# A change to a kernel

A Trainium2 kernel in Tile. Each change is traced through the code before it is run; then its result is given, and at the end why.

## The inputs

From the reference program:

~~~python
kernel_name = 'mk_gnn_preln_d4_gnn_r16_9c8155'
~~~

The reference program's inputs, by name, type and shape:

~~~text
x: float32 [3125, 64]
src: int32 [100000]
dst: int32 [100000]
edge_attr_64: float32 [100000, 64]
L0_gnn_W: float32 [8, 64, 64]
L0_gnn_a: float32 [8, 128, 1]
L0_gnn_merge_kernel: float32 [512, 64]
L1_gnn_w1_l: float32 [64, 64]
L1_gnn_b1: float32 [64]
L1_gnn_w1_r: float32 [64, 64]
L1_gnn_w2_l: float32 [64, 64]
L1_gnn_b2: float32 [64]
L1_gnn_w2_r: float32 [64, 64]
L2_gnn_W: float32 [64, 128]
L2_gnn_b: float32 [64]
L3_gnn_W_att: float32 [64, 512]
L3_gnn_att_src: float32 [8, 64]
L3_gnn_att_dst: float32 [8, 64]
L3_gnn_bias_att: float32 [64]
L3_gnn_W1: float32 [64, 128]
L3_gnn_b1: float32 [128]
L3_gnn_W2: float32 [128, 64]
L3_gnn_b2: float32 [64]
L3_gnn_ln1_g: float32 [64]
L3_gnn_ln1_b: float32 [64]
L3_gnn_ln2_g: float32 [64]
L3_gnn_ln2_b: float32 [64]
~~~

## The kernel

This version passes the check below. Parts that the changes do not touch are left out, as marked.

~~~python
from contextlib import ExitStack, contextmanager
import concourse.bass as bass
import concourse.tile as tile
from concourse import mybir
F32 = mybir.dt.float32
BF = mybir.dt.bfloat16
F8 = mybir.dt.float8e4
I16 = mybir.dt.int16
I32 = mybir.dt.int32
AF = mybir.ActivationFunctionType
ALU = mybir.AluOpType
AX = mybir.AxisListType
PSUM = bass.MemoryType.PSUM
DRAM = bass.MemoryType.DRAM
N, E, D, H = 3125, 100000, 64, 8
P = 128
NB = 25
NP = NB * P
# ... lines 19 to 24 left out
def rows(t):
    return t.rearrange("(b p) f -> p b f", p=P)
def bcast_row(ap, n):
    return bass.AP(tensor=ap.tensor, offset=ap.offset, ap=[[0, P], [1, n]])
class Nodes:
# ... lines 30 to 32 left out
    def scope(self, bufs=2):
# ... lines 34 to 39 left out
        nc.gpsimd.iota(io, pattern=[[1, P]], base=0, channel_multiplier=-1)
        self.ident = pool.tile([P, P], F32, name="ident")
# ... lines 42 to 54 left out
        asd = self.work.tile([H, 2 * D], F32, name="asd")
# ... lines 56 to 62 left out
        W0, a0, M0, W3, asd, L2 = self.raw
# ... lines 64 to 68 left out
        self.V0d = pool.tile([P, H, D], F32, name="v0d")
        self.U0 = pool.tile([D, 2 * H], F32, name="u0")
        self.U3 = pool.tile([D, 2 * H], F32, name="u3")
        def heads(Wt, av, U, V):
            pa = self.psum.tile([D, 2, H], F32, name="ta")
# ... lines 74 to 80 left out
            WT = self.work.tile([D, H, D], F32, name="WT")
            nc.scalar.copy(WT, pt)
            pu = self.psum.tile([D, 2, H], F32, name="ta")
# ... lines 84 to 90 left out
            pd = self.psum.tile([P, H, D], F32, name="ta")
# ... lines 92 to 111 left out
        pl = self.psum.tile([P, D], F32, name="ta")
# ... lines 113 to 116 left out
        pl2 = self.psum.tile([D, D], F32, name="ta")
# ... lines 118 to 126 left out
        for nm in ("g1b1", "g1b2", "L2b", "bias_att", "b2", "ln1_g", "ln1_b", "ln2_g", "ln2_b"):
# ... lines 128 to 132 left out
    def ln(self, out, X, relu=False, g=None, b=None):
        nc = self.nc
        s = self.work.tile([P, NB], F32, name="ln_s")
        nc.vector.tensor_reduce(s, X, axis=AX.X, op=ALU.add)
# ... lines 137 to 141 left out
        nc.vector.tensor_reduce(v, q, axis=AX.X, op=ALU.add)
        nc.scalar.activation(v, v, AF.Sqrt, bias=self.eps, scale=1.0 / D)
# ... lines 144 to 153 left out
        for b0 in range(0, NB, 4):
            n = min(4, NB - b0)
            p = self.psum.tile([f, 4, P], F32, name="ta")
# ... lines 157 to 163 left out
        for b0 in range(0, blocks, step):
# ... lines 165 to 171 left out
    def scores(self, h, U, name):
        hT = self.transposed(h, D, "hT")
        asd = self.pool.tile([P, NB, 2 * H], F32, name=name)
        self.linear([(hT, U)], 2 * H, lambda b0, b1, p: self.nc.vector.tensor_copy(asd[:, b0:b1, :], p))
        return asd
    def sage(self, out, A, S, bias, relu, resid=None):
# ... lines 178 to 190 left out
    def heads_out(self, p, agg, WS):
        nc = self.nc
        pt = self.psum.tile([P, 4, P], F32, name="ta")
# ... lines 194 to 199 left out
    def ffn(self, X, h, ao, pool=None):
# ... lines 201 to 206 left out
        for c in range(0, NP, 512):
            n = min(512, NP - c)
            p = self.psum.tile([P, 512], F32, name="ta")
            nc.tensor.matmul(p[:, :n], self.F1, xT[:, c:c + n], start=True, stop=True)
            nc.scalar.activation(fT[:, c:c + n], p[:, :n], AF.Relu, bias=self.b1)
        def evac(b0, b1, p):
            r = self.rowv["b2"][:, None, :].to_broadcast([P, b1 - b0, D])
            nc.vector.tensor_tensor(ao[:, b0:b1, :], p, r, ALU.add)
# ... lines 215 to 218 left out
class General:
    def __init__(self, tc, nodes, ins, out, ctx):
        self.tc, self.nc, self.nd, self.ins, self.out = tc, tc.nc, nodes, ins, out
        nc = self.nc
        self.pool = ctx.enter_context(tc.tile_pool(name="g_pool", bufs=1))
# ... lines 224 to 229 stand in the diff
        self.iop = self.pool.tile([P, 1], F32, name="g_iop")
    def ids(self, key, t, f32=False):
        nc = self.nc
        k = self.work.tile([P, TJ], I32, name="g_i" + key)
        nc.sync.dma_start(k, self.ins[key][:, bass.ds(t, TJ)])
        if not f32:
            return k
        kf = self.work.tile([P, TJ], F32, name="g_f" + key)
        nc.vector.tensor_copy(kf, k)
        return kf
    def erow(self, t):
        return self.attE[:, bass.ds(t, TJ), :]
    def gather(self, out, tab, idx):
        self.nc.gpsimd.indirect_dma_start(out=out, out_offset=None, in_=tab,
                                          in_offset=bass.IndirectOffsetOnAxis(ap=idx, axis=0))
    def aggregate(self, tab, gkey, okey, att, width, done):
        nc, tc, work = self.nc, self.tc, self.work
        nc.gpsimd.iota(self.iob, pattern=[[1, P]], base=0, channel_multiplier=0,
                       allow_small_or_imprecise_dtypes=True)
        with tc.For_i(0, NP, P) as b:
# ... lines 250 to 252 left out
            with tc.For_i(0, NT, TJ) as t:
# ... lines 254 to 262 left out
                for j in range(TJ):
                    g = work.tile([P, D], F32, name="g_g", bufs=4)
                    self.gather(g, tab, gi[:, j:j + 1])
                    oh = work.tile([P, P], F32, name="g_oh")
# ... lines 267 to 291 left out
        nc, work = self.nc, self.work
# ... lines 293 to 318 left out
        nc, work = self.nc, self.work
        nc.gpsimd.iota(self.iop, pattern=[[0, 1]], base=0, channel_multiplier=1,
                       allow_small_or_imprecise_dtypes=True)
# ... lines 322 to 341 left out
        nc, nd, dr, pool, work = self.nc, self.nd, self.dr, self.pool, self.work
        X = pool.tile([P, NB, D], F32, name="g_X")
        h = pool.tile([P, NB, D], F32, name="g_h")
        A = pool.tile([P, NB, P], F32, name="g_A")
        O = pool.tile([P, NB, D], F32, name="g_O")
# ... lines 347 to 353 left out
        nd.ln(h, X, relu=True)
# ... lines 355 to 378 left out
        nd.ln(h, X, relu=True)
# ... lines 380 to 386 left out
        for S, bias, last in ((nd.S1, "g1b1", False), (nd.S2, "g1b2", True)):
# ... lines 388 to 395 left out
        nd.ln(h, X, relu=True)
# ... lines 397 to 401 left out
        nd.ln(h, X, relu=True)
        to_dram(h)
        asd = nd.scores(h, nd.U3, "g_asd")
# ... lines 405 to 449 left out
CW = 16
WIN = NP // CW
WT = 5
# ... lines 453 to 455 left out
NS = 3136
HALVES = ((0, 384, 768, 1152, 1536), (1536, 1920, 2304, 2688, NS))
F16 = mybir.dt.float16
class Fast:
    def __init__(self, tc, nodes, ins, out, pool, dbg=None):
        self.tc, self.nc, self.nd, self.ins, self.out, self.pool = tc, tc.nc, nodes, ins, out, pool
# ... lines 462 to 465 left out
    def flag(self):
        self.nflag += 1
        return self.flags[:, self.nflag - 1:self.nflag]
    def iota(self, pool, shape, dt, name, pattern, base=0, mult=0):
        t = pool.tile(shape, dt, name=name)
        self.nc.gpsimd.iota(t, pattern=pattern, base=base, channel_multiplier=mult,
                            allow_small_or_imprecise_dtypes=True)
        return t
    def gather(self, out, tab, idx):
        self.nc.gpsimd.indirect_dma_start(out=out, out_offset=None, in_=tab,
                                          in_offset=bass.IndirectOffsetOnAxis(ap=idx, axis=0))
    def consts(self):
        nc, pool = self.nc, self.pool
        self.iota16 = self.iota(pool, [P, 512], I16, "iota16", [[1, 512]])
        self.iop = self.iota(pool, [P, 1], F32, "iop", [[0, 1]], mult=1)
# ... lines 481 to 489 stand in the diff
    def first_edge(self, work, dn, nb):
        nc = self.nc
        cnt = work.tile([P, nb], F32, name="fe_c")
        scr = work.tile([P, NT], F32, name="fe_s")
        for i in range(nb):
            nc.vector.tensor_scalar(scr, self.frow, dn[:, i:i + 1], None, ALU.is_lt, ALU.add,
                                    accum_out=cnt[:, i:i + 1])
        k = work.tile([P, nb], F32, name="fe_k")
        nc.vector.tensor_scalar(k, cnt, -1.0, 0.0, ALU.add, ALU.max)
        ki = work.tile([P, nb], I32, name="fe_ki")
        nc.vector.tensor_copy(ki, k)
        r = work.tile([P, nb], F32, name="fe_r")
        for i in range(nb):
            g = work.tile([P, P], I32, name="fe_g", bufs=2)
# ... lines 504 to 506 left out
            nc.vector.tensor_scalar(scr[:, :P], gf, dn[:, i:i + 1], None, ALU.is_lt, ALU.add,
                                    accum_out=r[:, i:i + 1])
        nc.vector.scalar_tensor_tensor(r, k, float(P), r, ALU.mult, ALU.add)
        return r
    def setup(self, work, psum):
# ... lines 512 to 521 left out
        lo = work.tile([P, NT + 8], I32, name="lo_a")
# ... lines 523 to 525 left out
        hi = work.tile([P, NT + 8], I32, name="lo_a")
# ... lines 527 to 530 left out
        ones = work.tile([P, P], F32, name="ones")
        nc.vector.memset(ones, 1.0)
        pr = psum.tile([P, 2, P], F32, name="cb")
# ... lines 534 to 545 left out
        nc.vector.tensor_scalar(dif, dif, float(CAP), None, ALU.is_gt, ALU.max, accum_out=self.flag())
# ... lines 547 to 552 left out
        nc.vector.tensor_reduce(self.flag(), self.frow, axis=AX.X, op=ALU.max)
    def late_setup(self, work, pool):
# ... lines 555 to 559 left out
        dn = self.iota(work, [P, NB], F32, "dn", [[P, NB]], mult=1)
# ... lines 561 to 569 left out
        base = self.frow.rearrange("p (c j) -> p c j", j=K)[:, :, 0:1].to_broadcast([P, CH, K])
        nc.vector.tensor_tensor(self.lrel.rearrange("p (c j) -> p c j", j=K),
                                self.drel.rearrange("p (c j) -> p c j", j=K), base, ALU.subtract)
        nc.vector.tensor_scalar(bad, self.lrel, 31.0, None, ALU.is_gt, ALU.max, accum_out=self.flag())
        nc.gpsimd.iota(bad, pattern=[[CW, CH], [0, K]], base=-SLACK, channel_multiplier=0,
                       allow_small_or_imprecise_dtypes=True)
        nc.vector.tensor_tensor(self.drel, self.drel, bad, ALU.subtract)
        nc.vector.tensor_scalar(bad, self.drel, 0.0, None, ALU.is_lt, ALU.max, accum_out=self.flag())
        nc.vector.tensor_scalar(bad, self.drel, 63.0, None, ALU.is_gt, ALU.max, accum_out=self.flag())
# ... lines 579 to 596 left out
        pl = work.tile([P, 1], I32, name="pl")
        nc.gpsimd.iota(pl, pattern=[[0, 1]], base=0, channel_multiplier=1)
        nc.vector.tensor_scalar(pl, pl, 31, None, ALU.bitwise_and)
        nc.vector.tensor_tensor(bi, bi, pl.to_broadcast([P, CH // 4]), ALU.add)
        nc.vector.tensor_scalar(bi, bi, P - 1, None, ALU.bitwise_and)
        self.row2 = pool.tile([P, CH // 4], F32, name="row2")
        nc.vector.tensor_copy(self.row2, bi)
    def count_fetch(self, b):
        nw = P // CW
        ed = self.cw.tile([P, nw, WT, 2], F32, name="ed", bufs=3)
        for i in range(nw):
            self.gather(ed[:, i].rearrange("p a b -> p (a b)"), self.lkD,
                        self.widx[:, b * nw + i:b * nw + i + 1])
        return ed
    def count_window(self, ed, key, st, i):
# ... lines 612 to 623 stand in the diff
            nc.tensor.matmul(pc.rearrange("p d h -> p (d h)"), ol[:, k, :], ky, start=k == 0, stop=k == WT - 1)
# ... lines 625 to 631 stand in the diff
            for q in range(n):
                nc.tensor.transpose(pt[:, q, :], st[:, h0 + q, :], self.identb)
            m = min(n * P, NS - h0 * P)
# ... lines 635 to 648 stand in the diff
            small = ctx.enter_context(tc.tile_pool(name="l0_small", bufs=1))
# ... lines 650 to 661 stand in the diff
                with tc.tile_pool(name="s_work", bufs=1) as sw:
                    self.setup(sw, psum)
                eds = {b: self.count_fetch(b) for b in range(2)}
                nd.load_weights()
                nd.ln(h, X, relu=True)
                hT = nd.transposed(h, D, "hT")
# ... lines 668 to 696 stand in the diff
                n = s1 - s0
# ... lines 698 to 773 stand in the diff
            st, post, W = {}, {}, {}
            for b in range(NB + 2):
                if b < NB:
                    if b + 2 < NB:
                        eds[b + 2] = self.count_fetch(b + 2)
                    ed = eds.pop(b)
                    key = self.cw.tile([P, nw, WT], F32, name="key", bufs=2)
                    nc.vector.scalar_tensor_tensor(key, ed[:, :, :, 1], float(NB * P * b),
                                                   self.woff.to_broadcast([P, nw, WT]), ALU.subtract, ALU.subtract)
                    st[b] = self.cw.tile([P, NB, P], BF, name="st", bufs=2)
                if 0 <= b - 1 < NB:
                    post[b - 1] = self.count_post(b - 1, st.pop(b - 1))
                for i in range(nw):
                    if b < NB:
# ... lines 788 to 793 stand in the diff
                            gain(u, b - 3, W[u])
                        W[u] = weigh(u, b - 2)
            for u in range(2):
# ... lines 797 to 823 stand in the diff
        xp = pool.tile([P, NB, 3 * D + 1], BF, name=name)
        r = pool.tile([P, NB, D], F32, name=name + "_r")
        nc.vector.memset(xp[:, :, 3 * D:], 1.0)
        nc.scalar.copy(xp[:, :, :D], h)
        nc.vector.tensor_tensor(r, h, xp[:, :, :D], ALU.subtract)
        nc.scalar.copy(xp[:, :, D:2 * D], r)
        nc.vector.tensor_tensor(r, r, xp[:, :, D:2 * D], ALU.subtract)
        nc.scalar.copy(xp[:, :, 2 * D:3 * D], r)
        return xp
    def layer1(self, X, h, late):
        tc, nc, nd = self.tc, self.nc, self.nd
        with ExitStack() as ctx:
            pool = ctx.enter_context(tc.tile_pool(name="l1_pool", bufs=1))
            psum = ctx.enter_context(tc.tile_pool(name="l1_psum", bufs=2, space=PSUM))
# ... lines 838 to 848 left out
            for last, (S, bias) in enumerate(((nd.S1, "g1b1"), (nd.S2, "g1b2"))):
                xp = self.parts(pool, h, "xp")
                nc.gpsimd.tensor_copy(A[:, :, D:], h)
                for b0 in range(0, NB, 2):
                    m = min(2, NB - b0)
                    if b0 == 8 and not last:
                        with tc.tile_pool(name="ls_work", bufs=1) as lw:
# ... lines 856 to 876 left out
    def layer2(self, X, h):
        tc, nc, nd = self.tc, self.nc, self.nd
        G = 4 * K
        HC = 1600
        with ExitStack() as ctx:
# ... lines 882 to 895 left out
            with tc.tile_pool(name="l2_psum", bufs=1, space=PSUM) as psum, \
                    tc.tile_pool(name="l2_work", bufs=4) as work:
# ... lines 898 to 958 left out
                p = nd.psum.tile([P, D], F32, name="ta")
# ... lines 960 to 964 left out
        tc, nc, nd = self.tc, self.nc, self.nd
        F = D + H
# ... lines 967 to 1069 left out
            def finish(b):
                ag = AG.pop(b)
                sl = work.tile([P, 2, 260], F32, name="sl", bufs=1)
                rd = work.tile([P, 2, 4], F32, name="rd3")
                for k in range(H):
                    s, q = divmod(k, 4)
                    nc.scalar.activation(sl[:, s, q * D:(q + 1) * D], h[:, b, :], AF.Copy,
                                         scale=selfa[:, b, k:k + 1])
                nc.scalar.copy(sl[:, :, 256:], selfa[:, b, :].rearrange("p (s q) -> p s q", s=2))
                nc.vector.tensor_tensor(ag, ag, sl, ALU.add)
                nc.vector.tensor_scalar(rd, ag[:, :, 256:], 1e-16, None, ALU.add)
                nc.vector.reciprocal(rd, rd)
                av = work.tile([P, H, D], F32, name="av", bufs=1)
                for k in range(H):
                    s, q = divmod(k, 4)
                    nc.scalar.activation(av[:, k, :], ag[:, s, q * D:(q + 1) * D], AF.Copy,
                                         scale=rd[:, s, q:q + 1])
                pt = psum.tile([P, 4, P], F32, name="l3pt")
                ak = av.rearrange("p (k hh) f -> p k (hh f)", hh=2)
                for k in range(4):
                    nc.tensor.transpose(pt[:, k, :], ak[:, k, :], nd.ident)
                aT = work.tile([P, 4, P], F32, name="aT3", bufs=1)
                nc.scalar.copy(aT, pt)
                po = psum.tile([P, D], F32, name="l3pt")
                for k in range(4):
                    nc.tensor.matmul(po, aT[:, k, :], nd.WS3[:, k, :], start=k == 0, stop=k == 3)
                nc.vector.scalar_tensor_tensor(ao[:, b, :], po, 1.0 / H, nd.rowv["bias_att"], ALU.mult, ALU.add)
# ... lines 1097 to 1157 left out
    def run(self):
        tc, nc, nd, pool = self.tc, self.nc, self.nd, self.pool
        self.opool = ()
        self.l2pe = set(range(1, 49, 3))
        self.dr = tc.tile_pool(name="f_dram", bufs=1, space=DRAM)
# ... lines 1163 to 1169 stand in the diff
            X = pool.tile([P, NB, D], F32, name="X")
            h = pool.tile([P, NB, D], F32, name="h")
            self.deg = pool.tile([P, NB], F32, name="deg")
            self.rdeg = pool.tile([P, NB], F32, name="rdeg")
            self.woff = self.iota(pool, [P, P // CW, 1], F32, "woff", [[CW * NB, P // CW], [0, 1]])
            nc.sync.dma_start(X, rows(self.ins["x"]))
            nd.basics()
            self.consts()
            def show(k):
                if k in self.dbg:
                    nc.sync.dma_start(rows(self.dbg[k]), X)
            self.layer0(X, h)
            with tc.tile_pool(name="late", bufs=1) as late:
# ... lines 1183 to 1191 left out
def build(tc, ins, out, dbg=None):
    nc = tc.nc
    with tc.tile_pool(name="n_pool", bufs=1) as pool:
        nd = Nodes(tc, ins, pool)
        fired = pool.tile([1, 1], I32, name="fired")
        with tc.tile_pool(name="f_pool", bufs=1) as fp:
            fast = Fast(tc, nd, ins, out, fp, dbg)
            fast.run()
            with tc.tile_pool(name="fl_psum", bufs=1, space=PSUM) as ps:
# ... lines 1201 to 1228 left out
    dst = np.concatenate([np.asarray(inputs["dst"]), (N + pad // 32).astype(np.int32)])
# ... lines 1230 to 1252 left out
~~~

## The check

Each version is built for the chip and then run in the instruction-level simulator with its race detector on. The run must end, and the outputs must be finite and agree with the reference within bounds. A version can fail by a data race, a semaphore race, a deadlock, NaN or inf, wrong values, a read of memory that it has not written, or a refusal by the build. The simulator fills memory that was never written with NaN and refuses most reads of bytes that still belong to an earlier tile. Tile gives a tile its slot at its first write; tiles of one tag take their slots in the order in which the code first writes them, while other ready work may be reordered; a deadlock over slots is found when the kernel is built.

## Change 1, to the kernel above

~~~diff
--- before.py
+++ after.py
@@ -224,6 +224,7 @@
         self.work = ctx.enter_context(tc.tile_pool(name="g_work", bufs=2))
         self.dr = ctx.enter_context(tc.tile_pool(name="g_dram", bufs=1, space=DRAM))
         self.psum = ctx.enter_context(tc.tile_pool(name="g_psum", bufs=1, space=PSUM))
+        nodes.pool = self.pool
         self.zero = self.pool.tile([P, 512], F32, name="g_zero")
         nc.vector.memset(self.zero, 0.0)
         self.iob = self.pool.tile([P, P], F32, name="g_iob")
@@ -481,9 +482,8 @@
         self.identb = pool.tile([P, P], BF, name="identb")
         nc.vector.tensor_copy(self.identb, self.nd.ident)
         self.iotab = self.iota(pool, [P, P], BF, "iotab", [[1, P]])
-        self.iota32 = self.iota(pool, [P, D], F32, "iota32", [[1, D]])
-        self.m16 = pool.tile([P, 1], F32, name="m16")
-        nc.vector.memset(self.m16, -16.0)
+        self.iota32w = self.iota(pool, [P, P], F32, "iota32", [[1, P]])
+        self.iota32 = self.iota32w[:, :D]
         self.sel = pool.tile([P, 4], F32, name="sel")
         s4 = self.iota(pool, [P, 4], F32, "s4", [[32, 4]])
         nc.vector.tensor_scalar(self.sel, s4, self.iop, None, ALU.is_equal)
@@ -612,12 +612,9 @@
         nc, work = self.nc, self.cw
         pc = self.cpsum.tile([P, CW, NB], F32, name="cb")
         ol = work.tile([P, WT, P], BF, name="ol", bufs=3)
-        if i in self.opool:
-            for k in range(WT):
-                nc.gpsimd.tensor_scalar(ol[:, k, :], self.iotab, ed[:, i, k, 0:1], None, ALU.is_equal)
-        else:
-            nc.vector.tensor_tensor(ol, self.iotab[:, None, :].to_broadcast([P, WT, P]),
-                                    ed[:, i, :, 0:1].to_broadcast([P, WT, P]), ALU.is_equal)
+        eng = nc.gpsimd if i in self.opool else nc.vector
+        eng.tensor_tensor(ol, self.iotab[:, None, :].to_broadcast([P, WT, P]),
+                          ed[:, i, :, 0:1].to_broadcast([P, WT, P]), ALU.is_equal)
         for k in range(WT):
             ky = work.tile([P, CW * NB], BF, name="ky", bufs=5)
             nc.vector.tensor_scalar(ky, self.iota16[:, :CW * NB], key[:, i, k:k + 1], None, ALU.is_equal)
@@ -625,7 +622,6 @@
         nc.scalar.copy(st[:, :, i * CW:(i + 1) * CW], pc.rearrange("p d h -> p h d"))
     def count_post(self, b, st):
         nc = self.nc
-        s8 = self.cw.tile([P, NB, P], F8, name="s8", bufs=1)
         for k, h0 in enumerate(range(0, NB, 8)):
             n = min(8, NB - h0)
             pt = self.cpsum.tile([P, 8, P], BF, name="tr")
@@ -635,14 +631,215 @@
             nc.scalar.activation(self.CT[:, b, h0 * P:h0 * P + m], pt.rearrange("p a b -> p (a b)")[:, :m],
                                  AF.Copy, saturate=False)
             yield
-            sv = st[:, h0:h0 + n, :].rearrange("p h d -> p (h d)")
-            dv = s8[:, h0:h0 + n, :].rearrange("p h d -> p (h d)")
-            nc.scalar.activation(dv, sv, AF.Relu, bias=self.m16, accum_out=self.mult[:, 4 * b + k:4 * b + k + 1],
-                                 saturate=False)
-            nc.scalar.activation(dv, sv, AF.Copy, saturate=False)
-            if k == 3:
-                nc.sync.dma_start(self.CD[b], s8.rearrange("p h d -> p (h d)"))
+            if k == 0:
+                s8 = self.cw.tile([P, NB, P], F8, name="s8", bufs=1).rearrange("p h d -> p (h d)")
+                nc.vector.tensor_scalar(s8, st.rearrange("p h d -> p (h d)"), 0.0, None, ALU.max, ALU.max,
+                                        accum_out=self.mult[:, b:b + 1], saturate=False)
+                nc.sync.dma_start(self.CD[b], s8)
             yield
+        nc.sync.dma_start(self.CTD[b * P:(b + 1) * P, :], self.CT[:, b, :])
+    def clip_lists(self, asd, pool, work, psum):
+        nc = self.nc
+        s2 = work.tile([P, 2, 2 * H], F32, name="cl_s")
+        sq = work.tile([P, NB, 2 * H], F32, name="ab0")
+        nc.scalar.activation(sq, asd, AF.Square)
+        for i, t in enumerate((asd, sq)):
+            nc.vector.tensor_reduce(s2[:, i, :], t.rearrange("p b k -> p k b"), axis=AX.X, op=ALU.add)
+        one = work.tile([P, P], F32, name="cl_1")
+        nc.vector.memset(one, 1.0)
+        ps = psum.tile([P, 4 * H], F32, name="ta")
+        nc.tensor.matmul(ps, one, s2.rearrange("p a k -> p (a k)"), start=True, stop=True)
+        nc.vector.tensor_scalar(s2.rearrange("p a k -> p (a k)"), ps, 1.0 / NP, None, ALU.mult)
+        m, v = s2[:, 0, :], s2[:, 1, :]
+        q = work.tile([P, 2 * H], F32, name="cl_v")
+        nc.vector.tensor_tensor(q, m, m, ALU.mult)
+        nc.vector.tensor_tensor(v, v, q, ALU.subtract)
+        nc.vector.tensor_scalar(v, v, 0.0, None, ALU.max)
+        nc.scalar.activation(v, v, AF.Sqrt)
+        thr = pool.tile([P, 2 * H], F32, name="cl_thr")
+        g = work.tile([P, H], F32, name="cl_g")
+        nc.vector.tensor_tensor(g, v[:, :H], v[:, H:], ALU.add)
+        nc.vector.tensor_scalar(g, g, 1e-30, None, ALU.max)
+        nc.vector.reciprocal(g, g)
+        nc.vector.tensor_tensor(g, g, v[:, :H], ALU.mult)
+        t = q[:, :H]
+        nc.vector.tensor_tensor(t, m[:, :H], m[:, H:], ALU.add)
+        nc.vector.tensor_scalar(t, t, -1.0, 2.0, ALU.mult, ALU.add)
+        nc.vector.tensor_tensor(t, t, g, ALU.mult)
+        nc.vector.tensor_tensor(thr[:, :H], t, m[:, :H], ALU.add)
+        nc.vector.tensor_scalar(thr[:, H:], thr[:, :H], -1.0, 2.0, ALU.mult, ALU.add)
+        self.thrD = thr[:, H:]
+        cnt = work.tile([P, 2], F32, name="cl_n")
+        pay = work.tile([P, 2, 8, 2], F32, name="cl_p")
+        nc.vector.tensor_copy(pay[:, :, :, 1], self.iop[:, :, None].to_broadcast([P, 2, 8]))
+        nc.vector.tensor_tensor(sq, asd, thr[:, None, :].to_broadcast([P, NB, 2 * H]), ALU.is_gt)
+        key = work.tile([P, 2, NB, H], F32, name="cl_k")
+        for i in range(2):
+            k = sq[:, :, i * H:i * H + H]
+            nc.vector.tensor_reduce(cnt[:, i:i + 1], k, axis=AX.XY, op=ALU.add)
+            nc.vector.tensor_tensor(key[:, i], k, self.iota16[:, 1:1 + NB * H].rearrange("p (b k) -> p b k", k=H),
+                                    ALU.mult)
+            c8 = work.tile([P, 8], F32, name="cl_8", bufs=2)
+            nc.vector.max(c8, key[:, i].rearrange("p b k -> p (b k)"))
+            nc.vector.tensor_copy(pay[:, i, :, 0], c8)
+        f = self.flag()
+        nc.vector.tensor_reduce(f, cnt, axis=AX.X, op=ALU.max)
+        nc.vector.tensor_scalar(f, f, 8.0, None, ALU.is_gt)
+        tri = work.tile([P, P], F32, name="cl_1")
+        nc.vector.tensor_scalar(tri, self.iota32w, self.iop, None, ALU.is_gt)
+        pb = psum.tile([P, 2], F32, name="ta")
+        nc.tensor.matmul(pb, tri, cnt, start=True, stop=True)
+        rank = work.tile([P, 2, 8], F32, name="cl_r")
+        nc.vector.tensor_tensor(rank, self.iota32w[:, None, :8].to_broadcast([P, 2, 8]),
+                                pb[:, :, None].to_broadcast([P, 2, 8]), ALU.add)
+        end = work.tile([P, 2], F32, name="cl_e")
+        nc.vector.tensor_tensor(end, pb, cnt, ALU.add)
+        f = self.flag()
+        nc.vector.tensor_reduce(f, end, axis=AX.X, op=ALU.max)
+        nc.vector.tensor_scalar(f, f, float(P), None, ALU.is_gt)
+        nz = work.tile([P, 2, 8], F32, name="cl_z")
+        nc.vector.tensor_scalar(nz, pay[:, :, :, 0], 0.0, None, ALU.is_gt)
+        nc.vector.tensor_scalar(rank, rank, 1.0, None, ALU.add)
+        nc.vector.tensor_tensor(rank, rank, nz, ALU.mult)
+        nc.vector.tensor_scalar(rank, rank, -1.0, None, ALU.add)
+        pl = psum.tile([P, 2, 2], F32, name="ta")
+        for i in range(2):
+            oh = work.tile([P, 8, P], F32, name="cl_oh")
+            nc.vector.tensor_tensor(oh, self.iota32w[:, None, :].to_broadcast([P, 8, P]),
+                                    rank[:, i, :, None].to_broadcast([P, 8, P]), ALU.is_equal)
+            for r in range(8):
+                nc.tensor.matmul(pl[:, i, :], oh[:, r, :], pay[:, i, r, :], start=r == 0, stop=r == 7)
+        res = work.tile([P, 2, 2], F32, name="cl_q2")
+        nc.vector.tensor_copy(res, pl)
+        valid = work.tile([P, 2], F32, name="cl_ok")
+        nc.vector.tensor_scalar(valid, res[:, :, 0], 0.0, None, ALU.is_gt)
+        ints = pool.tile([P, 5, 2], I32, name="cl_i")
+        fl = work.tile([P, 2], F32, name="cl_f")
+        nc.vector.tensor_scalar(fl, res[:, :, 0], -1.0, 0.0, ALU.add, ALU.max)
+        col, b, k, p, node = [ints[:, i, :] for i in range(5)]
+        nc.vector.tensor_copy(col, fl)
+        nc.vector.tensor_copy(p, res[:, :, 1])
+        nc.vector.tensor_scalar(b, col, 3, None, ALU.logical_shift_right)
+        nc.vector.tensor_scalar(k, col, H - 1, None, ALU.bitwise_and)
+        nc.vector.scalar_tensor_tensor(node, b, P, p, ALU.mult, ALU.add)
+        self.clnode = node
+        self.clnf = pool.tile([P, 2], F32, name="cl_nf")
+        nc.vector.tensor_copy(self.clnf, node)
+        kf = work.tile([P, 2], F32, name="cl_kf")
+        nc.vector.tensor_copy(kf, k)
+        nc.vector.tensor_scalar(kf, kf, 1.0, None, ALU.add)
+        nc.vector.tensor_tensor(kf, kf, valid, ALU.mult)
+        nc.vector.tensor_scalar(kf, kf, -1.0, None, ALU.add)
+        self.clsel = pool.tile([P, 2, H], F32, name="cl_sel")
+        nc.vector.tensor_tensor(self.clsel, self.iota32w[:, None, :H].to_broadcast([P, 2, H]),
+                                kf[:, :, None].to_broadcast([P, 2, H]), ALU.is_equal)
+        g5 = work.tile([P, 2, 5], I32, name="cl_5")
+        nc.gpsimd.iota(g5, pattern=[[-5 * H, 2], [1, 5]], base=5 * H, channel_multiplier=0)
+        self.clrow = pool.tile([P, 2, 5], I32, name="cl_row")
+        nc.vector.scalar_tensor_tensor(self.clrow, k[:, :, None].to_broadcast([P, 2, 5]), 5, g5, ALU.mult, ALU.add)
+        g25 = work.tile([P, NB], I32, name="cl_25")
+        nc.gpsimd.iota(g25, pattern=[[NP, NB]], base=0, channel_multiplier=0)
+        nc.vector.scalar_tensor_tensor(p[:, 0:1], p[:, 0:1], NB, b[:, 0:1], ALU.mult, ALU.add)
+        self.clcnt = pool.tile([P, NB], I32, name="cl_cnt")
+        nc.vector.tensor_tensor(self.clcnt, g25, p[:, 0:1].to_broadcast([P, NB]), ALU.add)
+    def clip_sums(self, h, work, psum):
+        nc = self.nc
+        CG = 5 * P
+        cD = self.cw.tile([P, NB, P], F8, name="s8", bufs=1).rearrange("p h d -> p (h d)")[:, :NS]
+        self.gather(cD.bitcast(I32), self.CTD[:, :].bitcast(I32), self.clnode[:, 1:2])
+        self.clx = work.tile([P, D], F32, name="cl_x", bufs=1)
+        self.gather(self.clx, self.hD, self.clnode[:, 1:2])
+        aS = work.tile([P, 2, 2 * H], F32, name="cl_a", bufs=1)
+        for i in range(2):
+            self.gather(aS[:, i, :], self.asdD, self.clnode[:, i:i + 1])
+        yield
+        ev = work.tile([P, 8], F32, name="cl_ev", bufs=1)
+        a2 = work.tile([P, 3, H], F32, name="cl_a2", bufs=1)
+        nc.vector.tensor_tensor(a2[:, 0, :], aS[:, 0, :H], self.clsel[:, 0, :], ALU.mult)
+        nc.vector.tensor_tensor(a2[:, 1, :], aS[:, 1, H:], self.clsel[:, 1, :], ALU.mult)
+        nc.vector.tensor_tensor(a2[:, 2, :], self.thrD, self.clsel[:, 0, :], ALU.mult)
+        nc.vector.tensor_reduce(ev[:, 0:3], a2, axis=AX.X, op=ALU.add)
+        nc.vector.memset(ev[:, 3:4], 2.0)
+        as_, ad_, thr, two, nF, RS, nB = [ev[:, i:i + 1] for i in range(7)]
+        nc.scalar.activation(nF, as_, AF.Exp, scale=0.8)
+        nc.scalar.activation(RS, as_, AF.Exp, scale=-0.2, bias=two)
+        nc.scalar.activation(nB, ad_, AF.Exp)
+        nc.vector.tensor_scalar(nF, nF, -1.0, None, ALU.mult)
+        nc.vector.tensor_scalar(nB, nB, -1.0, None, ALU.mult)
+        tab = self.asTD.rearrange("k (g c) -> (k g) c", c=CG)
+        u = [self.cw.tile([P, 1600], F32, name="st", bufs=2) for _ in range(2)]
+        self.clu = u
+        def scores(i, g):
+            r = work.tile([P, CG], F32, name="w", bufs=4)
+            self.gather(r, tab, self.clrow[:, i, g:g + 1])
+            return r
+        for g in range(5):
+            r = scores(1, g)
+            F = work.tile([P, CG], F32, name="w", bufs=4)
+            nc.scalar.activation(F, r, AF.Exp, scale=0.8)
+            nc.scalar.activation(r, r, AF.Exp, scale=-0.2, bias=two)
+            nc.vector.scalar_tensor_tensor(F, F, nB, r, ALU.mult, ALU.add)
+            for k in range(2):
+                lo, hi = max(g * CG, HALVES[k][0]), min((g + 1) * CG, HALVES[k][-1])
+                if lo < hi:
+                    nc.vector.scalar_tensor_tensor(u[k][:, lo - HALVES[k][0]:hi - HALVES[k][0]],
+                                                   F[:, lo - g * CG:hi - g * CG], 0.0, cD[:, lo:hi],
+                                                   ALU.min, ALU.mult)
+            yield
+        cS = self.cw.tile([P, NB, P], F8, name="s8", bufs=1)
+        cv = self.CD.rearrange("b p (h d) -> (b p h) d", d=P).bitcast(I32)
+        for b in range(NB):
+            self.gather(cS[:, b, :].bitcast(I32), cv, self.clcnt[:, b:b + 1])
+        yield
+        pc = psum.tile([P, 512], F32, name="cb")
+        for g in range(5):
+            r = scores(0, g)
+            E = work.tile([P, 5, P], F32, name="w", bufs=4)
+            Ef = E.rearrange("p b d -> p (b d)")
+            nc.scalar.activation(Ef, r, AF.Exp)
+            nc.vector.scalar_tensor_tensor(Ef, r, thr, Ef, ALU.is_le, ALU.mult)
+            nc.vector.tensor_scalar(Ef, Ef, nF, RS, ALU.mult, ALU.add)
+            nc.vector.scalar_tensor_tensor(E, E, 0.0, cS[:, 5 * g:5 * g + 5, :], ALU.min, ALU.mult)
+            yield
+            vT = work.tile([P, 5, P], F32, name="w", bufs=4)
+            for b0, n in ((0, 4), (4, 1)):
+                pt = psum.tile([P, 4, P], F32, name="tr")
+                for k in range(n):
+                    nc.tensor.transpose(pt[:, k, :], E[:, b0 + k, :], self.nd.ident)
+                nc.scalar.copy(vT[:, b0:b0 + n, :], pt[:, :n, :])
+            for k in range(5):
+                b = 5 * g + k
+                nc.tensor.matmul(pc[:, :D], vT[:, k, :], h[:, b, :], start=b == 0, stop=b == NB - 1,
+                                 skip_group_check=True)
+                nc.tensor.matmul(pc[:, D:D + 1], vT[:, k, :], self.ones32[:, :1], start=False, stop=b == NB - 1,
+                                 skip_group_check=True)
+            yield
+        cs = work.tile([P, D + 1], F32, name="cl_cs", bufs=1)
+        nc.vector.tensor_copy(cs, pc[:, :D + 1])
+        self.cls = work.tile([P, 3, D + 1], BF, name="cl_c3", bufs=1)
+        for k in range(3):
+            nc.vector.tensor_copy(self.cls[:, k, :], cs)
+            if k < 2:
+                nc.vector.tensor_tensor(cs, cs, self.cls[:, k, :], ALU.subtract)
+        self.cloh = work.tile([P, NS], BF, name="cl_oh", bufs=1)
+        for c in range(0, NS, 512):
+            n = min(512, NS - c)
+            nf = work.tile([P, 1], F32, name="cl_nf2", bufs=1)
+            nc.vector.tensor_scalar(nf, self.clnf[:, 0:1], float(-c), None, ALU.add)
+            nc.vector.tensor_scalar(self.cloh[:, c:c + n], self.iota16[:, :n], nf, None, ALU.is_equal)
+        yield
+    def clip_head(self, hd, work):
+        nc = self.nc
+        cx = work.tile([P, D], F32, name="cl_hx")
+        c1 = work.tile([P, D], F32, name="cl_h1")
+        sx = work.tile([P, 3, D], BF, name="cl_hs")
+        s1 = work.tile([P, 3, D], BF, name="cl_ht")
+        d, s = self.clsel[:, 1, hd:hd + 1], self.clsel[:, 0, hd:hd + 1]
+        nc.vector.tensor_scalar(cx, self.clx, d, None, ALU.mult)
+        nc.vector.tensor_copy(c1, d.to_broadcast([P, D]))
+        nc.vector.tensor_scalar(sx, self.cls[:, :, :D], s, None, ALU.mult)
+        nc.vector.tensor_scalar(s1, self.cls[:, :, D:].to_broadcast([P, 3, D]), s, None, ALU.mult)
+        return (cx, sx), (c1, s1)
     def layer0(self, X, h):
         tc, nc, nd = self.tc, self.nc, self.nd
         with ExitStack() as ctx:
@@ -650,12 +847,14 @@
             self.CT = small.tile([P, NB, NS], F8, name="CT")
             asd = small.tile([P, NB, 2 * H], F32, name="asd0")
             Bd = small.tile([P, NB, H], F32, name="Bd")
-            ones = small.tile([P, 32], F32, name="ones32")
+            ones = self.ones32 = small.tile([P, D], F32, name="ones32")
             nc.vector.memset(ones, 1.0)
+            tiny = small.tile([P, 1], F32, name="tiny")
+            nc.vector.memset(tiny, 1e-30)
             psum = ctx.enter_context(tc.tile_pool(name="l0_psum", bufs=1, space=PSUM))
             self.cpsum = psum
             self.cw = ctx.enter_context(tc.tile_pool(name="c_work", bufs=1))
-            self.mult = self.cw.tile([P, 4 * NB], F32, name="mult")
+            self.mult = self.cw.tile([P, NB], F32, name="mult")
             nw = P // CW
             with nd.scope():
                 nd.load_inputs()
@@ -668,29 +867,39 @@
                 nd.linear([(hT, nd.U0)], 2 * H, lambda b0, b1, p: nc.vector.tensor_copy(asd[:, b0:b1, :], p))
                 for c in range(0, NP, 512):
                     n = min(512, NP - c)
-                    asT = nd.work.tile([H, 512], F32, name="asT", bufs=2)
-                    p = nd.psum.tile([H, 512], F32, name="ta")
-                    nc.tensor.matmul(p[:, :n], nd.U0[:, :H], hT[:, c:c + n], start=True, stop=True)
+                    asT = nd.work.tile([2 * H, 512], F32, name="asT", bufs=2)
+                    p = nd.psum.tile([2 * H, 512], F32, name="ta")
+                    nc.tensor.matmul(p[:, :n], nd.U0, hT[:, c:c + n], start=True, stop=True)
                     nc.scalar.copy(asT[:, :n], p[:, :n])
                     nc.sync.dma_start(self.asTD[:, c:c + n], asT[:, :n])
+                nc.sync.dma_start(rows(self.asdD), asd)
+                nc.sync.dma_start(rows(self.hD), h)
                 a_d = asd[:, :, H:]
                 ab = nd.work.tile([P, NB, 2 * H], F32, name="ab0")
                 nc.scalar.activation(ab, asd, AF.Abs)
                 f = self.flag()
                 nc.vector.tensor_reduce(f, ab, axis=AX.XY, op=ALU.max)
                 nc.vector.tensor_scalar(f, f, 3.0, None, ALU.is_gt)
+                self.clip_lists(asd, small, nd.work, nd.psum)
                 nc.scalar.activation(Bd, a_d, AF.Exp, scale=0.2)
             acc = ctx.enter_context(tc.tile_pool(name="l0_acc", bufs=2, space=PSUM))
             work = ctx.enter_context(tc.tile_pool(name="l0_work", bufs=2))
+            OT = work.tile([P, 2, 2, 448], F32, name="OT", bufs=1)
+            nc.gpsimd.memset(OT, 0.0)
+            selb = work.tile([P, 4, D], F32, name="selb", bufs=1)
+            nc.vector.tensor_copy(selb, self.sel[:, :, None].to_broadcast([P, 4, D]))
             O = X
             AR, ACC, WA = {}, {}, {}
-            KD = 4 * P
+            KD, KT = 6 * P, 6 * P // 4
             def load_row(u):
                 hd, hf = divmod(u, 2)
                 cuts = HALVES[hf]
                 AR[u] = work.tile([P, 1600], F32, name="ar")
                 n = cuts[-1] - cuts[0]
                 nc.sync.dma_start(AR[u][:, :n], self.asTD[hd:hd + 1, cuts[0]:cuts[-1]].to_broadcast([P, n]))
+            def width(u, i):
+                cuts = HALVES[u % 2]
+                return cuts[i] - cuts[0], cuts[i + 1] - cuts[i], (i % 2) * D
             def weigh(u, b):
                 hd, hf = divmod(u, 2)
                 s0, s1 = HALVES[hf][0], HALVES[hf][-1]
@@ -698,76 +907,122 @@
                 w = work.tile([P, 1600], F32, name="w", bufs=4)[:, :n]
                 nc.scalar.activation(w, AR[u][:, :n], AF.Exp, bias=asd[:, b, H + hd:H + hd + 1], scale=0.8)
                 nc.vector.scalar_tensor_tensor(w, w, Bd[:, b, hd:hd + 1], self.CT[:, b, s0:s1], ALU.max, ALU.mult)
-                if b == 0:
-                    WA[u] = work.tile([P, 1600 - KD], F32, name="wa")[:, :n - KD]
-                    nc.gpsimd.tensor_copy(WA[u], w[:, KD:])
-                else:
-                    nc.gpsimd.tensor_tensor(WA[u], WA[u], w[:, KD:], ALU.add)
+                if u >= 2:
+                    if b == 0:
+                        WA[u] = work.tile([P, 1600 - KD], F32, name="wa")[:, :n - KD]
+                        nc.gpsimd.tensor_copy(WA[u], w[:, KD:])
+                    else:
+                        nc.gpsimd.tensor_tensor(WA[u], WA[u], w[:, KD:], ALU.add)
                 return w
             def gain(u, b, w):
-                hd, hf = divmod(u, 2)
-                cuts = HALVES[hf]
-                s0 = cuts[0]
+                n = HALVES[u % 2][-1] - HALVES[u % 2][0]
                 if b == 0:
                     ACC[u] = [acc.tile([P, 512], F32, name=nm) for nm in ("num0", "num1", "den")]
                 num, den = ACC[u][:2], ACC[u][2]
+                last = b == NB - 1
                 for i in range(4):
-                    c0, m, q = cuts[i] - s0, cuts[i + 1] - cuts[i], (i % 2) * D
+                    c0, m, q = width(u, i)
                     nc.tensor.matmul(num[i // 2][q:q + D, :m], h[:, b, :], w[:, c0:c0 + m],
-                                     start=b == 0, stop=b == NB - 1)
+                                     start=b == 0, stop=last and u < 2, skip_group_check=True)
                 for i in range(4):
-                    nc.tensor.matmul(den[32 * i:32 * i + 32, :P], ones, w[:, i * P:(i + 1) * P],
-                                     start=b == 0, stop=b == NB - 1)
+                    if u < 2:
+                        c0, m, _ = width(u, i)
+                    else:
+                        c0, m = i * KT, KT
+                    nc.tensor.matmul(den[32 * i:32 * i + 32, :m], ones[:, :32], w[:, c0:c0 + m],
+                                     start=b == 0, stop=last)
+            def clipped(u, dst, part, start, stop):
+                cx, sx = CL[u // 2][part]
+                s0 = HALVES[u % 2][0]
+                for i in range(4):
+                    c0, m, q = width(u, i)
+                    o = dst[i // 2][q:q + D, :m]
+                    nc.tensor.matmul(o, cx, self.clu[u % 2][:, c0:c0 + m], start=start, stop=False,
+                                     skip_group_check=True)
+                for k in range(3):
+                    for i in range(4):
+                        c0, m, q = width(u, i)
+                        o = dst[i // 2][q:q + D, :m]
+                        nc.tensor.matmul(o, sx[:, k, :], self.cloh[:, s0 + c0:s0 + c0 + m], start=False,
+                                         stop=stop and k == 2, skip_group_check=True)
+            def both(u, f):
+                m1 = width(u, 3)[1]
+                for i in range(2):
+                    f(i, slice(0, P), slice(0, 384))
+                if m1 > 384:
+                    f(1, slice(D, P), slice(384, m1))
             def evacuate(u):
                 num, den = ACC[u][:2], ACC[u][2]
-                m1 = HALVES[u % 2][4] - HALVES[u % 2][3]
-                ns = [work.tile([P, 448], F32, name=f"ns{i}", bufs=1) for i in range(2)]
-                ds = work.tile([P, P], F32, name="ds", bufs=1)
-                nc.scalar.copy(ds, den[:, :P])
-                nc.scalar.copy(ns[0][:, :384], num[0][:, :384])
-                nc.scalar.copy(ns[1][:, :384], num[1][:, :384])
-                if m1 > 384:
-                    nc.scalar.copy(ns[1][D:, 384:m1], num[1][D:, 384:m1])
-                ACC[u] = ns + [ds]
+                first = u < 2
+                nd_ = f"ds{u}" if first else "ds"
+                dw_ = 448 if first else KT
+                ds = work.tile([P, dw_], F32, name=nd_, bufs=1)
+                if first:
+                    for i in range(4):
+                        m = width(u, i)[1]
+                        nc.scalar.copy(ds[32 * i:32 * i + 32, :m], den[32 * i:32 * i + 32, :m])
+                        if m < 448:
+                            nc.vector.memset(ds[32 * i:32 * i + 32, m:], 0.0)
+                else:
+                    nc.scalar.copy(ds, den[:, :KT])
+                if first:
+                    ns = [work.tile([P, 448], F32, name=f"nr{u}{i}", bufs=1) for i in range(2)]
+                    both(u, lambda i, r, c: nc.scalar.copy(ns[i][r, c], num[i][r, c]))
+                    num = ns
+                ACC[u] = (num, ds)
             def finish(u):
                 hd, hf = divmod(u, 2)
-                *ns, ds = ACC.pop(u)
-                wa = WA.pop(u)
-                fa = psum.tile([P, 512], F32, name="tr")
-                fb = psum.tile([P, 512], F32, name="cb")
-                dn = fa[:, 384:400]
-                nc.tensor.matmul(dn[:, :4], ds, self.sel, start=True, stop=True)
-                for c in range(4, 12 + hf):
-                    m = P if c < 12 else D
-                    nc.tensor.matmul(dn[:m, c:c + 1], wa[:, c * P - KD:c * P - KD + m], ones[:, :1],
+                num, ds = ACC.pop(u)
+                if u < 2:
+                    f = [psum.tile([P, 512], F32, name=nm) for nm in ("tr", "cb")]
+                    clipped(u, f, 0, True, True)
+                    both(u, lambda i, r, c: nc.vector.tensor_tensor(num[i][r, c], num[i][r, c], f[i][r, c], ALU.add))
+                    yield
+                f = [psum.tile([P, 512], F32, name=nm) for nm in ("tr", "cb")]
+                clipped(u, f, 1, True, False)
+                if u < 2:
+                    for i in range(4):
+                        _, m, q = width(u, i)
+                        nc.tensor.matmul(f[i // 2][q:q + D, :m], selb[:, i, :], ds[:, :m], start=False, stop=True,
+                                         skip_group_check=True)
+                else:
+                    for j in range(4):
+                        q = j // 2 * D
+                        nc.tensor.matmul(f[0][q:q + D, j % 2 * KT:j % 2 * KT + KT], selb[:, j, :], ds,
+                                         start=False, stop=True, skip_group_check=True)
+                    wa = WA.pop(u)
+                    for i in (2, 3):
+                        c0, m, q = width(u, i)
+                        nc.tensor.matmul(f[1][q:q + D, :m], ones, wa[:, c0 - KD:c0 - KD + m], start=False, stop=True,
+                                         skip_group_check=True)
+                rd = [work.tile([P, 448], F32, name=f"rd{i}", bufs=1) for i in range(2)]
+                both(u, lambda i, r, c: nc.scalar.activation(rd[i][r, c], f[i][r, c], AF.Identity, bias=tiny[r]))
+                yield
+                both(u, lambda i, r, c: nc.vector.reciprocal(rd[i][r, c], rd[i][r, c]))
+                both(u, lambda i, r, c: nc.vector.tensor_tensor(rd[i][r, c], num[i][r, c], rd[i][r, c], ALU.mult))
+                yield
+                f = [psum.tile([P, 512], F32, name=nm) for nm in ("tr", "cb")]
+                for i in range(4):
+                    _, m, q = width(u, i)
+                    nc.tensor.matmul(f[i // 2][q:q + D, :m], nd.V0d[q:q + D, hd, :], rd[i // 2][q:q + D, :m],
                                      start=True, stop=True)
-                rd = work.tile([P, 16], F32, name="rd")
-                nc.vector.tensor_scalar(rd[:, :12], dn[:, :12], 1e-30, None, ALU.max)
-                nc.vector.reciprocal(rd[:, :12], rd[:, :12])
-                if hf:
-                    nc.vector.tensor_scalar(rd[:D, 12:13], dn[:D, 12:13], 1e-30, None, ALU.max)
-                    nc.vector.reciprocal(rd[:D, 12:13], rd[:D, 12:13])
-                av, bv = [t[:, :384].rearrange("p (i k f) -> p i k f", i=2, f=D) for t in (fa, fb)]
-                for t, rs in ((av, slice(0, D)), (bv, slice(D, P))):
-                    for i in range(2):
-                        for k in range(3):
-                            nc.tensor.matmul(t[:, i, k, :], ns[i][rs, k * P:(k + 1) * P], nd.V0d[rs, hd, :],
-                                             start=True, stop=True)
-                if hf:
-                    nc.tensor.matmul(fb[:64, 384:448], ns[1][D:, 384:448], nd.V0d[D:, hd, :], start=True, stop=True)
-                o0 = 12 * hf
-                tmp = work.tile([P, 13, D], F32, name="tmp", bufs=1) if hd else O[:, o0:o0 + 12 + hf, :]
-                for i in range(4):
-                    nc.vector.tensor_tensor(tmp[:, 3 * i:3 * i + 3, :], (av, bv)[i % 2][:, i // 2],
-                                            rd[:, 3 * i:3 * i + 3, None].to_broadcast([P, 3, D]), ALU.mult)
-                if hf:
-                    nc.vector.tensor_scalar(tmp[:64, 12, :], fb[:64, 384:448], rd[:64, 12:13], None, ALU.mult)
-                if hd:
-                    ov = O[:, o0:o0 + 12, :]
-                    nc.vector.tensor_tensor(ov, ov, tmp[:, :12, :], ALU.add)
-                    if hf:
-                        ol = O[:64, NB - 1, :]
-                        nc.vector.tensor_tensor(ol, ol, tmp[:64, 12, :], ALU.add)
+                yield
+                both(u, lambda i, r, c: nc.vector.tensor_tensor(OT[r, hf, i, c], OT[r, hf, i, c], f[i][r, c], ALU.add))
+            def close(hf):
+                for c0, nm in ((0, "tr"), (8, "cb")):
+                    f = psum.tile([P, 8, D], F32, name=nm)
+                    cs = list(range(c0, min(c0 + 8, 12)))
+                    for c in cs:
+                        i, k = divmod(c, 3)
+                        q = i % 2 * D
+                        nc.tensor.transpose(f[:, c - c0, :], OT[q:q + D, hf, i // 2, k * P:k * P + P],
+                                            nd.ident[q:q + D, q:q + D])
+                    n = len(cs)
+                    ov = O[:, 12 * hf + c0:12 * hf + c0 + n, :]
+                    nc.vector.tensor_copy(ov, f[:, :n, :])
+                    if hf and c0:
+                        nc.tensor.transpose(f[:D, n, :], OT[D:, 1, 1, 384:448], nd.ident[D:, D:])
+                        nc.vector.tensor_copy(O[:D, NB - 1, :], f[:D, n, :])
             for u in range(2):
                 load_row(u)
             nc.vector.memset(O[64:, NB - 1, :], 0.0)
@@ -788,6 +1043,8 @@
                         self.count_window(ed, key, st[b], i)
                     if b - 1 in post:
                         next(post[b - 1])
+                        if i == nw - 1:
+                            next(post[b - 1], None)
                     if 0 <= b - 2 < NB and i % 4 == 1:
                         u = i // 4
                         if b > 2:
@@ -797,27 +1054,41 @@
                 gain(u, NB - 1, W[u])
             f = self.flag()
             nc.vector.tensor_reduce(f, self.mult, axis=AX.X, op=ALU.max)
-            nc.vector.tensor_scalar(f, f, 0.0, None, ALU.is_gt)
+            nc.vector.tensor_scalar(f, f, 16.0, None, ALU.is_gt)
             if "CT" in self.dbg:
                 nc.sync.dma_start(self.dbg["CT"], self.CT.rearrange("p b s -> p (b s)"))
+            CL = {}
+            clip = self.clip_sums(h, work, psum)
             todo = []
+            fin = None
             for u in range(2 * H):
                 hd, hf = divmod(u, 2)
                 if u >= 2:
                     for b in range(NB):
                         gain(u, b, weigh(u, b))
-                        if b == 2 and todo:
-                            finish(todo.pop(0))
                         if b == 3 and u + 1 < 2 * H:
                             load_row(u + 1)
+                        if clip is not None:
+                            if next(clip, self) is self:
+                                clip = None
+                                for k in range(2):
+                                    CL[k] = self.clip_head(k, work)
+                            continue
+                        if fin is None and todo:
+                            fin = finish(todo.pop(0))
+                        if fin is not None and b % 2 and next(fin, self) is self:
+                            fin = None
+                    if hf and hd + 1 < H:
+                        CL[hd + 1] = self.clip_head(hd + 1, work)
+                    clipped(u, ACC[u][:2], 0, False, True)
+                evacuate(u)
                 if u == 0:
                     load_row(2)
-                evacuate(u)
-                if u == 0:
-                    finish(0)
-                else:
-                    todo.append(u)
-            finish(todo.pop())
+                todo.append(u)
+            close(0)
+            for _ in finish(todo.pop()):
+                pass
+            close(1)
             nc.vector.scalar_tensor_tensor(O, O, 0.2, O, ALU.mult, ALU.max)
     def parts(self, pool, h, name):
         nc = self.nc
@@ -1163,7 +1434,10 @@
         with self.dr as self.dr:
             dr = self.dr
             self.CD = dr.tile([NB, P, NB * P], F8, name="CD")
-            self.asTD = dr.tile([H, NP], F32, name="asTD")
+            self.CTD = dr.tile([NP, NS], F8, name="CTD")
+            self.asTD = dr.tile([2 * H, NP], F32, name="asTD")
+            self.asdD = dr.tile([NP, 2 * H], F32, name="asdD")
+            self.hD = dr.tile([NP, D], F32, name="hD")
             self.dmodD = dr.tile([1, EP], BF, name="dmodD")
             self.srcD = dr.tile([1, EP], I16, name="srcD")
             self.lkD = dr.tile([EP + 1024, 2], F32, name="lkD")
~~~

### Trace

1. Hunks in order.
- `General.__init__`: `nodes.pool = self.pool`.
- `consts`: `iota32w` [128,128] fp32, `iota32` is its first 64 columns, `m16` removed.
- `count_window`: one `tensor_tensor`, engine chosen by `opool`.
- `count_post`: `s8` is now written once by VectorE at `k == 0`, `mult[:, b]`, new DMA to `CTD`. New functions `clip_lists`, `clip_sums`, `clip_head`, using tags "s8", "st", "w", "cl_1", "ab0" and PSUM tags "ta", "cb", "tr".
- `layer0` head: `ones` [128,64], `tiny`, `mult` [128,25].
- `asT` has 16 rows, DMAs to `asdD` and `hD`; `OT`, `selb`, `KD = 768`, `KT = 192`.
- `gain`, `clipped`, `both`, `evacuate`, `finish` (now a generator), `close`.
- Count loop: an extra `next(post[b - 1], None)`.
- Main loop: drives `clip` and `fin`; threshold on `mult` is 16.
- `run`: new DRAM tiles `CTD`, `asdD`, `hD`; `asTD` has 16 rows.

2. `count_window` and `count_post`. `self.opool = ()`, so `eng` is always `nc.vector`. `nw = 128 // 16 = 8`, and the generator yields twice for each of k = 0..3, eight times. The ninth `next` at `i == nw - 1` runs the `CTD` DMA. The four activations cover columns 0..1024, ..2048, ..3072 and `m = min(128, 3136 - 3072) = 64`, so all 3136 columns of `CT[:, b, :]` are written first. `CTD` rows 0..3199 get written for b = 0..24.

3. Slots of "st" and "s8" in `clip_sums`. `u[0]` and `u[1]` take both "st" slots after `st[23]` and `st[24]` are released by their `count_post`. [128,1600] fp32 is 6400 B, equal to [128,25,128] bf16. The writes cover `u[0][:, 0:1536]` and `u[1][:, 0:1600]` (g = 2 splits 1280..1920 at 1536; g = 4 ends at 3136), and `clipped` reads at most those ranges. `cS` takes the one "s8" slot after the last read of `cD` at g = 4, which the code issues earlier. Neither tag forms a cycle.

4. Tag "w", `bufs=4`. Each trip of u = 2 writes one `w`, read at once by `gain` and the GpSimd add. Second loop, g: `r`, `E`, yield, the next `w`, then `vT`. At `vT`'s first write only `E` is still needed, and `r` is done after `scalar_tensor_tensor(Ef, r, thr, ...)`. Four slots suffice. `clip_sums` has 1 + 5 + 1 + 10 + 1 = 18 yields, so it ends at b = 18 of u = 2, and `CL[0]`, `CL[1]` exist before `clipped(2, ...)`.

5. `pc` group. `pc[:, :D]` starts at b = 0 and clears the bank's bits; `pc[:, D:D + 1]` with `start=False` finds its bit clear and overwrites, then adds. Columns are disjoint, so this is the idiom of one start per bank and quadrant. `pt` lives under "tr", a different bank.

6. How far does `finish` lag? `finish` has four `next` calls for u < 2 plus a closing one (three yields plus the first `yield` make four, the fifth call ends it), and four calls in all for u ≥ 2. It advances only at odd b.
- u = 2: b = 19 starts `finish(0)`; b = 21, 23 advance it to its third yield. `todo = [1, 2]` after `evacuate(2)`.
- u = 3: b = 1, 3 end `finish(0)`; b = 5..13 run `finish(1)`; b = 15..21 run `finish(2)`. `evacuate(3)` follows.
- u = 4: `finish(3)` at b = 1..7, and one behind from then on.

7. Is there a PSUM slot cycle? `acc` has two slots for each of num0, num1, den. `ACC[2]` needs those of `ACC[0]`, copied to SBUF by `evacuate(0)`; `ACC[3]` likewise follows `ACC[1]`. `ACC[4]` at u = 4, b = 0 needs `ACC[2]`'s slot, which `finish(2)` released during u = 3. `ACC[5]` needs `ACC[3]`'s, released at u = 4, b = 3. "ds" (one slot): `ds` of u = 2 is read at u = 3, b = 15, before `evacuate(3)` writes the next. "wa" (two slots): `WA[4]` follows `WA[2]`, read at u = 3. `CL[2]` takes `CL[0]`'s slots at the end of u = 3, after `finish(1)`. `AR[3]` loads at u = 2, b = 3, into `AR[1]`'s freed slot. Banks: 6 for `acc` plus "cb" and "tr" make 8. No deadlock here.

8. The end of the loop. At u = 15 `finish(14)` runs at b = 1..7 and ends; `close(0)` then reads `OT[:, 0]` complete, and `finish(15)` precedes `close(1)`. `OT` is zeroed by the memset before its first add.

9. Denominator groups in `finish`. `clipped(u, f, 1, True, False)` starts each (bank, partition half) once: i = 0 on `f[0][0:64]`, i = 1 on `f[0][64:128]`, separate quadrants. For u ≥ 2, den quadrant j holds `w` columns 192j..192j+192; `selb[:, j, :]` picks partition 32j into `f[0][q:q+64, (j%2)*192..]`, which matches cuts 0..384 and 384..768. `wa` covers columns from 768: c0 - KD = 0 and 384, end 832 = 1600 - 768. All contract over 128 partitions, one row tile.

10. The last matmuls of `finish`: `matmul(f[i // 2][q:q + D, :m], nd.V0d[q:q + D, hd, :], rd[i // 2][q:q + D, :m])`. i = 0 uses rows 0..63 and i = 1 rows 64..127, different row tiles, in bank `f[0]`. The Trainium skill, page "PSUM — Partial Sum Buffer", states that different row tiles cannot access the same bank at once, and measured the collision for one bank and quadrant. Here the outputs are partitions 0..63 and 64..127, different quadrants, so by the measured rule this stays only a doubt.

11. `close(hf)`: `transpose(f[:, c - c0, :], OT[q:q + D, hf, i // 2, ...], nd.ident[q:q + D, q:q + D])`. For `c0 = 0`, `f` is [128,8,64] fp32 = 2048 B, one bank. c = 0,1,2 have i = 0, q = 0; c = 3,4,5 have i = 1, q = 64; c = 6,7 have i = 2, q = 0. Each input is [64,128], so each output covers all 128 partitions of that bank. c = 2 is a write from row tile 0 and c = 3 from row tile 64, issued back to back into the same bank and the same four quadrants. No other engine touches `f` between them: `tensor_copy(ov, f[:, :n, :])` comes after all eight. Two TensorE writes to one tile get queue order only, which does not keep different row tiles apart. The removed code split exactly these cases, `av` with `slice(0, D)` in `fa` and `bv` with `slice(D, P)` in `fb`; that separation is gone. For `c0 = 8`, c = 8 (q = 0) and c = 9 (q = 64) repeat the pattern. This is a bank conflict.

12. Space. `CT` takes 78400 B per partition; `l0_work` gains `OT` 7168 B, four `nr` tiles 7168 B, `rd` 3584 B, `ds0`/`ds1` 3584 B, `cloh` 6272 B and smaller tiles, and loses `tmp`, `ns` and part of `wa`. The other pools are left out, so the total cannot be formed.

13. Operands. The integer `scalar_tensor_tensor` calls and the fp8 `tensor_scalar` with `accum_out` run on VectorE in SBUF; values stay below 2^24 (`clcnt` at most 24·3200 + 3199 = 79999, inside 80000 rows). Each VectorE add takes at most one PSUM input. Whether the builder accepts every such form, the Trainium skill does not say.

14. Weighing. Slots, generators and first writes close. A refusal for space or an operand would come first but is not shown by the printed lines. The row-tile writes of step 11 share a bank and quadrants on every schedule, with step 10 a possible earlier case of the same kind. The forecast is a PSUM bank conflict reported as a data race.

Verdict before the run: it fails with a data race (chance of passing: 17 in 100).

### Result

The version failed with a data race.

~~~text
PsumBankConflict: PSUM bank conflict (core 0): PE WRITE(tr_12195) and the earlier PE WRITE(tr_12195) both use PSUM bank 1, partitions 0-31, and nothing orders them: the earlier instruction is PE instruction #7533 and engine PE is only synchronized with PE instructions through #7512. PSUM collision: two Tensor Engine matmuls from different row tiles (stationary operands at SBUF partitions 0 and 64, tiling mode 64x128) write the same PSUM bank quadrant (partitions 0-127 and 0-127) without ordering. The PE array runs different row tiles of one tiling mode concurrently; on trn2 this is NRT error 1004 (PSUM_COLLISION) at 4 or more fp32 columns per matmul and silently wrong sums at 1-2 columns.
Prior Instruction I-12198 :  PE Matmult out=[dt.float32@tr_12195_set+128:[[512, 128], [1, 64]]] in=[dt.float32@ident_83_set:[[128, 64], [1, 64]], dt.float32@OT_635_set+256:[[1792, 64], [1, 128]]] start_tensor_calc=True stop_tensor_calc=True is_transpose=True tile_size=(64, 128) tile_position=(0, 0) 
Current Instruction I-12199 :  PE Matmult out=[dt.float32@tr_12195_set+192:[[512, 128], [1, 64]]] in=[dt.float32@ident_83_set+8256:[[128, 64], [1, 64]], dt.float32@OT_635_set+114688:[[1792, 64], [1, 128]]] start_tensor_calc=True stop_tensor_calc=True is_transpose=True tile_size=(64, 128) tile_position=(64, 0) 
~~~

## Trying a fix

Step 11 found it: `tr_12195` is the `f` of `close(0)`; I-12198 is `c = 2` from row tile 0 and I-12199 is `c = 3` from row tile 64, column 192. Each row tile needs its own bank, including the `c0 = 8` tile and the `384:448` transpose.

~~~diff
--- before.py
+++ after.py
@@ -1010,18 +1010,17 @@
                 both(u, lambda i, r, c: nc.vector.tensor_tensor(OT[r, hf, i, c], OT[r, hf, i, c], f[i][r, c], ALU.add))
             def close(hf):
-                for c0, nm in ((0, "tr"), (8, "cb")):
+                for r, nm in ((0, "tr"), (1, "cb")):
                     f = psum.tile([P, 8, D], F32, name=nm)
-                    cs = list(range(c0, min(c0 + 8, 12)))
-                    for c in cs:
-                        i, k = divmod(c, 3)
-                        q = i % 2 * D
-                        nc.tensor.transpose(f[:, c - c0, :], OT[q:q + D, hf, i // 2, k * P:k * P + P],
-                                            nd.ident[q:q + D, q:q + D])
-                    n = len(cs)
-                    ov = O[:, 12 * hf + c0:12 * hf + c0 + n, :]
-                    nc.vector.tensor_copy(ov, f[:, :n, :])
-                    if hf and c0:
-                        nc.tensor.transpose(f[:D, n, :], OT[D:, 1, 1, 384:448], nd.ident[D:, D:])
-                        nc.vector.tensor_copy(O[:D, NB - 1, :], f[:D, n, :])
+                    q = r * D
+                    for s in range(2):
+                        for k in range(3):
+                            nc.tensor.transpose(f[:, 3 * s + k, :], OT[q:q + D, hf, s, k * P:k * P + P],
+                                                nd.ident[q:q + D, q:q + D])
+                    for s in range(2):
+                        o0 = 12 * hf + 6 * s + 3 * r
+                        nc.vector.tensor_copy(O[:, o0:o0 + 3, :], f[:, 3 * s:3 * s + 3, :])
+                    if hf and r:
+                        nc.tensor.transpose(f[:D, 6, :], OT[D:, 1, 1, 384:448], nd.ident[D:, D:])
+                        nc.vector.tensor_copy(O[:D, NB - 1, :], f[:D, 6, :])
             for u in range(2):
                 load_row(u)
~~~

"tr" now receives only row tile 0 and "cb" only row tile 64. Their six and at most seven blocks of 64 columns fit a bank, and no slot or space is added. Output blocks remain 12 * hf + 6 * s + 3 * r + k. The matmuls of step 10 use different quadrants and ran before the failing pair. The remaining risk is a hidden fault after `close(0)`, or wrong values from the clipping, which the race had kept from comparison. Chance of passing: 84 in 100.

The patched version passed the check.

The run confirms the split: in `close` each PSUM tile now takes one row tile, the `384:448` transpose included, and the outputs agree; the patched version was not run on a chip. The fault is cured without added waits and nothing of the change is given up. "'tr' now receives only row tile 0" is true of `close` alone: the last matmuls of `finish` still write `f[0]`, tag "tr", from rows 0..63 and 64..127, in different quadrants.

## Why change 1 failed

The deciding rule is in the message and in the Trainium skill, "PSUM — Partial Sum Buffer": TensorE writes from different row tiles of one tiling mode must not hit one bank × quadrant unordered. Before the change `av` in `fa` took rows 0..63 and `bv` in `fb` rows 64..127, so the two never met in a bank. By that page a chip would be harmed: error 1004 at four or more fp32 columns, and these write 64 (not run on a chip).

The trace in hindsight. Step 11 decided it. Step 6 holds on a recount: `finish(0)` has four yields; b = 19, 21, 23 of u = 2 reach the third, b = 1 of u = 3 the fourth, and b = 3 ends it. Step 10's doubt: those matmuls stand unchanged in the patched version and write different quadrants; the simulator accepts them, the chip is not run. Steps 12 and 13 left open what rested on left-out pools and builder behaviour; the build accepted both.

To carry over. When TensorE transposes or matmuls take operands from different row tiles (here start partitions 0 and 64), check whether their outputs share a PSUM bank and quadrant. If so, and both run in one tiling mode, queue order does not separate them: give each row tile its own PSUM tile, or have the later write wait for the earlier one to complete.
